# A change to a kernel

A Trainium2 kernel in raw Bass. Each change is traced through the code before it is run; then its result is given, and at the end why.

## The inputs

From the reference program:

~~~python
kernel_name = 'mk_seq_postln_d1_jaxref_r4_a7640d'
_drawn_inputs = setup_inputs
def setup_inputs(seed: int=0):
    np.random.seed(seed)
    _w = jnp.asarray
    def _L0_attn_setup():
        import jax, jax.numpy as jnp
        import numpy as np
        B, S, D, H = (2, 512, 512, 16)
        HD = D // H
        key = jax.random.key(seed)
        kx, kq, kk, kv, ko = jax.random.split(key, 5)
        scale = 1.0 / np.sqrt(D)
        return {'x': jax.random.normal(kx, (B, S, D), dtype=jnp.float32), 'wq': jax.random.normal(kq, (D, D), dtype=jnp.float32) * scale, 'wk': jax.random.normal(kk, (D, D), dtype=jnp.float32) * scale, 'wv': jax.random.normal(kv, (D, D), dtype=jnp.float32) * scale, 'wo': jax.random.normal(ko, (D, D), dtype=jnp.float32) * scale}
    _L0_attn_in = _L0_attn_setup()
    def _L0_ffn_setup():
        import jax, jax.numpy as jnp
        import numpy as np
        RANK = 64
        SCALING = 1.0 / RANK
        TEMPERATURE = 1.0
        key = jax.random.key(seed)
        k_x, k_a, k_b, k_w = jax.random.split(key, 4)
        B_, S, D = (4, 512, 512)
        E, R, O = (8, RANK, 512)
        x = jax.random.normal(k_x, (B_, S, D), dtype=jnp.float32)
        A = jax.random.normal(k_a, (E, R, D), dtype=jnp.float32) * (1.0 / np.sqrt(D))
        Bw = jax.random.normal(k_b, (E, O, R), dtype=jnp.float32) * 0.02
        Wr = jax.random.normal(k_w, (E, D), dtype=jnp.float32) * (1.0 / np.sqrt(D))
        br = jnp.zeros((E,), dtype=jnp.float32)
        return {'x': x, 'A': A, 'B': Bw, 'Wr': Wr, 'br': br}
    _L0_ffn_in = _L0_ffn_setup()
    _d = {'L0_attn_x': _L0_attn_in['x'], 'L0_attn_wq': _L0_attn_in['wq'], 'L0_attn_wk': _L0_attn_in['wk'], 'L0_attn_wv': _L0_attn_in['wv'], 'L0_attn_wo': _L0_attn_in['wo'], 'L0_ffn_A': _L0_ffn_in['A'], 'L0_ffn_B': _L0_ffn_in['B'], 'L0_ffn_Wr': _L0_ffn_in['Wr'], 'L0_ffn_br': _L0_ffn_in['br']}
    _x0 = _d['L0_attn_x']
    _d['L0_attn_x'] = jax.random.normal(jax.random.fold_in(jax.random.key(seed), 1), (4, 1024, 512), dtype=_x0.dtype)
    del _x0
    return _d
def setup_inputs(seed=0):
    import zlib
    import numpy as np
    out = dict(_drawn_inputs(seed))
    spreads = {'L0_ffn_br': (0.0, 0.8)}
    factors = {'L0_ffn_A': 8.0, 'L0_ffn_B': 8.0, 'L0_ffn_Wr': 8.0}
    for name, (base, spread) in spreads.items():
        noise = np.random.default_rng([zlib.crc32(name.encode()), seed]).standard_normal(out[name].shape)
        drawn = base * np.exp(spread * noise) if base else spread * noise
        out[name] = jnp.asarray(drawn.astype(out[name].dtype))
    for name, factor in factors.items():
        out[name] = (out[name] * factor).astype(out[name].dtype)
    return out
~~~

## The kernel

This version passes the check below. Parts that the changes do not touch are left out, as marked.

~~~python
from contextlib import ExitStack
import concourse.bass as bass
from concourse import mybir
def build_attention_lora_moe_block(nc, xT, x, wqT, wkT, wvT, woT, aT, bT, wrT, br, out):
    f32, f32r = mybir.dt.float32, mybir.dt.float32r
    ALU, ACT, AX = mybir.AluOpType, mybir.ActivationFunctionType, mybir.AxisListType
    D, TOK = xT.shape
    B, S, _ = x.shape
    E = br.shape[1]
    R = aT.shape[1] // E
    HD = 32
    H = D // HD
    KT = D // 128
    KB = S // 128
    PAIRS = H // 2
    QUADS = H // 4
    UNITS = 2 * KB
    HALVES = 2 * UNITS
    SLOTS = B * PAIRS
    LAST = SLOTS - 1
    MAXES = 4 * KB
    ADDS = UNITS - 2
    KS = 3 * HD + 2
# ... lines 24 to 35 stand in the diff
        return [(kind, KB * b + first + m) for m in range(n)]
    def expert_pieces(b, fill):
        fill = list(fill)
        some = [len(fill) * (n + 1) // (KB + 2) - len(fill) * n // (KB + 2) for n in range(KB + 2)]
        def take(n):
            return [fill.pop(0) for _ in range(some[n])]
        at = KB * b
        pieces = [("t1", at)] + take(0) + [("lg", at), ("h", at), ("t1", at + 1)] + take(1) + [("t2", at)]
        for t in range(KB):
            if t + 1 < KB:
                pieces += [("lg", at + t + 1), ("h", at + t + 1)]
            pieces += ([("z", at + t)] if t + 1 < KB else [])
            if t + 2 < KB:
                pieces.append(("t1", at + t + 2))
            if t + 1 < KB:
                pieces.append(("t2", at + t + 1))
# ... lines 52 to 58 stand in the diff
            until = total * sum(rooms[:room + 1]) / sum(rooms)
            while n < len(pieces) and (room + 1 == len(rooms) or spent + size[n] / 2 <= until):
                out[-1].append(pieces[n])
# ... lines 62 to 117 stand in the diff
    CLOSING += [("t1", FIRST), ("lg", FIRST), ("h", FIRST), ("t1", FIRST + 1), ("lg", FIRST + 1)]
# ... lines 119 to 127 left out
    NORM, NORMS = {}, []
    for batch in range(B):
        for kind in ("o", "z"):
# ... lines 131 to 136 left out
    def ends(half, kind):
        return [n for k, n in ENDS.get(half, ()) if k == kind]
    ctx = ExitStack()
# ... lines 140 to 158 stand in the diff
        yT, hm, hmT = sb("yT", [128, D]), sb("hm", [128, E * R]), sb("hmT", [128, E * R])
        mxc, mm = sb("mxc", [128, 2, MAXES]), sb("mm", [128, 2, KB])
        mrow = sb("mrow", [2 * KB, 2, 128], f32r)
        ident, ones, rank = sb("ident", [128, 128]), sb("ones", [128, 32]), sb("rank", [128, E])
# ... lines 163 to 167 left out
        eq, eqm, gate = sb("eq", [128, E]), sb("eqm", [128, 1]), sb("gate", [128, E])
        sc, mx, w = [ps(f"sc{i}") for i in range(2)], [ps(f"mx{i}") for i in range(NMX)], [ps(f"w{i}") for i in range(2)]
# ... lines 170 to 177 stand in the diff
        m_loaded = sem("m_loaded")
# ... lines 179 to 185 stand in the diff
        stats_done, mv_done, dev_step, nmr_done = sem("stats_done"), sem("mv_done"), sem("dev_step"), sem("nmr_done")
        y_done, t1_ready, yT_done = sem("y_done"), sem("t1_ready"), sem("yT_done")
        lg_ready, lg_copied, h_ready = sem("lg_ready"), sem("lg_copied"), sem("h_ready")
        nlmax_done, lexp_done, gate_step, hm_done = sem("nlmax_done"), sem("lexp_done"), sem("gate_step"), sem("hm_done")
# ... lines 190 to 196 stand in the diff
        ring = [w[len(ORDER) % 2], mx[0], mx[1], mx[2], sc[0], sc[1], w[1 - len(ORDER) % 2]]
        for n, piece in enumerate(CLOSING):
            late = CLOSING[n - 7] if n > 6 else ORDER[-2] if n == 0 else ORDER[-1] if n == 6 else None
            BANK["last", piece], BEFORE["last", piece] = ring[n % 7], late
        def stack(q, i):
            return (stack0[:, q % 3, :, :], stack1[:, q % 2, :, :])[i]
# ... lines 203 to 213 stand in the diff
            p, k = divmod(v, UNITS)
# ... lines 215 to 218 left out
        def _(sp):
            xT_v = xT.rearrange("(k p) t -> p k t", p=128)
            def load_x(b, c):
# ... lines 222 to 246 stand in the diff
                sp.wait_ge(lo_done, n + 1)
                sp.dma_start(qk_d[b, hi:hi + 2, 128 * g:128 * g + 128, 512 * c:512 * c + 512].rearrange("l d t -> d l t"),
                             split[:, n % 2, :, :].bitcast(f32)).then_inc(qk_stored[n % 2], 16)
            def load_stack(q, i):
                b, h = q // PAIRS, 2 * (q % PAIRS) + i
                for stored in qk_stored:
                    sp.wait_ge(stored, 16 * (2 * (q // 2) + 2))
                free = q - (3, 2)[i]
                if free >= 0:
                    sp.wait_ge(sc_ready, HALVES * (free + 1))
                for n, (k_part, q_part) in enumerate(((K_HI, Q_HI), (K_LO, Q_HI), (K_HI, Q_LO))):
                    sp.dma_start(stack(q, i)[HD * n:HD * n + HD, :, :].bitcast(f32),
                                 qk_d[b, k_part:q_part + 1:q_part - k_part, HD * h:HD * h + HD, :].rearrange("s d t -> d s t")) \
                        .then_inc((loaded0[q % 3], loaded1[q % 2])[i], 16)
            def load_max(q):
                sp.wait_ge(mx_done, TURN["max_t", q] + 1)
                for i in range(2):
                    for a in range(2):
# ... lines 265 to 271 stand in the diff
                    sp.dma_start(spread_s[HD * j:HD * j + HD, :], den_s[HD * j:HD * j + 1, :].rearrange("a (r t) -> a r t", t=16)) \
                        .then_inc(den_spread, 16)
            def store_rec(s):
                sp.wait_ge(rec_done, s + 1)
                sp.dma_start(den_d[s].rearrange("j (r t) -> (j r) t", t=16), spread_s[:, :]).then_inc(rec_stored, 16)
            def load_rden(s):
                sp.wait_ge(rec_stored, 16 * (s + 1))
                for j in range(4):
                    sp.dma_start(den_s[HD * j:HD * j + HD, :], den_d[s, j:j + 1, :].to_broadcast([HD, 512])).then_inc(rden_loaded, 16)
            def store(b, t, n=2):
                sp.wait_ge(out_done, KB * b + t + n)
# ... lines 283 to 327 stand in the diff
            sp.wait_ge(out_stored, 64 * B + 16)
        @block.gpsimd
        def _(pool):
# ... lines 331 to 335 left out
            pool.memset(mone[:, :], -1.0).then_inc(const_ready, 1)
# ... lines 337 to 359 stand in the diff
                pool.wait_ge(mv_done, group + 1)
                if group:
                    pool.wait_ge(nmr_done, group)
                pool.tensor_tensor(ve[:, 0:n], mv[:, g, 1], eps_s[:, 0:n], ALU.add).then_inc(dev_step, 1)
# ... lines 364 to 400 left out
        @block.tensor
# ... lines 402 to 434 stand in the diff
                                 start=(kt == 0 or only), stop=(kt == KT - 1))
                if kt == KT - 1:
                    done.then_inc(o_ready, 1)
# ... lines 438 to 449 left out
            def lg(n, _, bank):
                pe.wait_ge(yT_done, n + 1)
                for kt in range(KT):
                    done = pe.matmul(bank[:, 0:E], yT[:, 128 * kt:128 * kt + 128], wr_s[:, kt, :], start=(kt == 0), stop=(kt == KT - 1))
                done.then_inc(lg_ready, 1)
# ... lines 455 to 460 stand in the diff
            def t2(n, _, bank):
# ... lines 462 to 464 left out
                done.then_inc(t2_ready, 1)
            def z(n, kt, bank):
                if kt == 0:
                    pe.wait_ge(hmT_done, n + 1)
# ... lines 469 to 480 stand in the diff
                pe.wait_ge(comb_done, q + 1)
                turn = TURN["max_t", q]
                pe.wait_ge(mx_done, turn - NMX + 1)
                pe.transpose(mx[turn % NMX][0:2 * KB, 0:128], mm[:, :, :].rearrange("p i a -> p (i a)"), ident[:, :]).then_inc(mt_ready, 1)
            KIND = {"qk": qk, "v": v, "o": o, "part": part, "t1": t1, "lg": lg, "h": h, "t2": t2, "z": z, "den": den}
            def max_item(g):
                q, m = divmod(g, MAXES)
                i, qb, c = m // (2 * KB), m // 2 % KB, m % 2
                if m % (2 * KB) == 0:
                    pe.wait_ge((loaded0[q % 3], loaded1[q % 2])[i], 48 * (q // (3, 2)[i] + 1))
                if TURN[g] >= NMX:
                    pe.wait_ge(mx_done, TURN[g] - NMX + 1)
                pe.matmul(mx[TURN[g] % NMX][:, :], stack(q, i)[0:3 * HD, 1, 128 * qb:128 * qb + 128],
                          stack(q, i)[0:3 * HD, 0, 512 * c:512 * c + 512], start=True, stop=True).then_inc(mx_ready, 1)
# ... lines 495 to 503 left out
            def out_block(s, kb):
# ... lines 505 to 509 left out
                for c in range(2):
                    for i in range(2):
                        at, head = HD * (2 * c + i), 2 * (s % PAIRS) + i
                        done = pe.matmul(pv[at:at + HD, :], V[:, kb, HD * head:HD * head + HD],
                                         P[:, (UNITS * s + 2 * kb + i) % NP, 512 * c:512 * c + 512],
# ... lines 515 to 521 stand in the diff
                    max_t(n)
# ... lines 523 to 528 left out
            for half in range(HALVES * SLOTS):
# ... lines 530 to 539 stand in the diff
                    out_block(s, (k - 3) // 2)
# ... lines 541 to 546 left out
            for piece in CLOSING:
# ... lines 548 to 551 left out
                else:
                    for c in range(CHUNKS[kind]):
# ... lines 554 to 562 stand in the diff
                    act.wait_ge(add_done, adds_until(unit - NP))
                act.wait_ge(sc_ready, 2 * unit + c + 1)
                act.activation(P[:, unit % NP, 512 * c:512 * c + 512], sc[c][:, :], ACT.Exp).then_inc(exp_done, 1)
# ... lines 566 to 570 left out
            def copy_v(n):
# ... lines 572 to 574 left out
                act.activation(V[:, n % KB, :], BANK["v", n][:, :], ACT.Copy).then_inc(v_done, 1)
            def copy_out(s):
                act.wait_ge(pv_done, KB * (s + 1))
# ... lines 578 to 588 stand in the diff
                    act.wait_ge(m_loaded, 64 * q)
                act.activation(mrow[:, 0, :], mx[TURN["max_t", q] % NMX][0:2 * KB, 0:128], ACT.Copy).then_inc(mhi_done, 1)
# ... lines 591 to 603 left out
            def layer_norm(kind, n):
                b, t = divmod(n, KB)
# ... lines 606 to 614 stand in the diff
                    copy_max(n)
            for half in range(HALVES * SLOTS):
# ... lines 617 to 623 stand in the diff
                for kind, n in ENDS.get(half, ()):
# ... lines 625 to 628 left out
                    elif kind == "t1":
# ... lines 630 to 637 stand in the diff
                    for late in (6, 7):
                        for n in ends(half - late, kind):
# ... lines 640 to 646 stand in the diff
                    if t < 4:
# ... lines 648 to 660 left out
        def _(dve):
            def max_item(g):
                q, m = divmod(g, MAXES)
                dve.wait_ge(mx_ready, g + 1)
                dve.tensor_reduce(mxc[:, q % 2, m:m + 1], mx[TURN[g] % NMX][:, :], AX.X, ALU.max).then_inc(mx_done, 1)
                if m == MAXES - 1:
                    dve.wait_ge(mx_done, TURN[g] + 1)
                    if q:
                        dve.wait_ge(mt_ready, q)
                    dve.tensor_reduce(mm[:, :, :], mxc[:, q % 2, :].rearrange("p (i a c) -> p i a c", i=2, c=2), AX.X,
                                      ALU.max, negate=True).then_inc(comb_done, 1)
            def max_lo(q):
# ... lines 673 to 678 stand in the diff
                                  ALU.subtract).then_inc(lo_done, 1)
            def reciprocal(s):
                dve.wait_ge(den_spread, 64 * (s + 1))
# ... lines 682 to 693 stand in the diff
                                  pv_s[64 * c:64 * c + 64, LAST % 2, :], den_s[64 * c:64 * c + 64, :], ALU.mult).then_inc(norm_done, 1)
# ... lines 695 to 722 left out
            def largest_logit(n, bank):
# ... lines 724 to 730 stand in the diff
                dve.tensor_reduce(lmax[:, :], lsb[:, :], AX.X, ALU.max).then_inc(gate_step, 1)
            def gates(n):
                at = 5 * n
# ... lines 734 to 752 left out
            dve.memset(stack0[3 * HD:KS, :, 0, :].bitcast(f32), 1.0).then_inc(const_ready, 1)
            dve.memset(stack1[3 * HD:KS, :, 0, :].bitcast(f32), 1.0).then_inc(const_ready, 1)
            dve.memset(ones[:, :], 1.0).then_inc(const_ready, 1)
# ... lines 756 to 776 stand in the diff
                        lo_part(n)
# ... lines 778 to 785 left out
                    elif kind == "h":
# ... lines 787 to 793 stand in the diff
            for kind, n in CLOSING:
# ... lines 795 to 801 stand in the diff
                    add_attention(n, bank)
# ... lines 803 to 834 left out
~~~

## The check

Each version is built for the chip and then run in the instruction-level simulator with its race detector on. The run must end, and the outputs must be finite and agree with the reference within bounds. A version can fail by a data race, a semaphore race, a deadlock, NaN or inf, wrong values, a read of memory that it has not written, or a refusal by the build. The simulator fills memory that was never written with NaN and refuses most reads of bytes that still belong to an earlier tile.

## Change 1, to the kernel above

~~~diff
--- before.py
+++ after.py
@@ -24,12 +24,15 @@
     NP, NMX = 6, 3
     LEAD = 4
     MAX_AHEAD = MAXES + 2 * LEAD
+    MAX_AT = 26
     EPS, SCALING = 1e-5, 1.0 / R
     K_HI, K_LO, Q_HI, Q_LO = range(4)
-    QK_OF = ((0, 0), (1, 0), (0, 1), (1, 1))
+    QK_OF = ((0, 0), (0, 1), (1, 0), (1, 1))
+    SLICES = 2 * QUADS
     CHUNKS = {"qk": KT, "v": KT, "o": KT, "part": KT - 1, "h": KT, "z": KT, "t1": 1, "t2": 1, "lg": 1, "den": 1}
-    WEIGHT = {"t1": 2, "t2": 2, "lg": 4, "den": 0}
-    SEGMENTS = ((0, 10), (10, 26), (26, 32))
+    COST = {"qk": 13, "v": 13, "t1": 8, "t2": 8}
+    def cost(kind):
+        return COST.get(kind, 16)
     def qks(b, first, n):
         return [("qk", 16 * b + first + m) for m in range(n)]
     def tiles(kind, b, first, n):
@@ -52,7 +55,7 @@
             pieces += take(t + 2)
         return pieces + fill + [("z", at + KB - 1)]
     def spread(pieces, rooms):
-        size = [WEIGHT.get(kind, 4 * CHUNKS[kind]) for kind, _ in pieces]
+        size = [cost(kind) * CHUNKS[kind] for kind, _ in pieces]
         total, spent, out, n = sum(size), 0, [], 0
         for room in range(len(rooms)):
             out.append([])
@@ -62,56 +65,63 @@
                 spent += size[n]
                 n += 1
         return out
-    PLAN = {}
+    PLAN, FROM, SPLIT_AT = {}, {}, {}
     for batch in range(B):
         at, final = PAIRS * batch, batch + 1 == B
         if batch == 0:
-            PLAN[at] = (qks(0, 8, 1), qks(0, 9, 2), qks(0, 11, 1))
-            PLAN[at + 1] = (qks(0, 12, 1), qks(0, 13, 2), qks(0, 15, 1))
+            PLAN[at], PLAN[at + 1], PLAN[at + 2] = qks(0, 7, 3), qks(0, 10, 3), qks(0, 13, 3)
+            PLAN[at + 3], FROM[at + 3] = qks(1, 0, 1), 25
+            for n in range(3):
+                PLAN[at + 4 + n] = qks(1, 1 + 5 * n, 5)
+            PLAN[at + 7] = tiles("v", 1, 0, 4)
         else:
-            PLAN[at] = (tiles("v", batch, 4, 2), tiles("v", batch, 6, 2) + tiles("o", batch - 1, 0, 1), tiles("o", batch - 1, 1, 1))
-            PLAN[at + 1] = (tiles("o", batch - 1, 2, 2), tiles("o", batch - 1, 4, 3), tiles("o", batch - 1, 7, 1))
-        fill = qks(batch + 1, 0, 14) if not final else []
-        pieces = expert_pieces(batch - 1, fill) if batch else fill
-        rooms = ([2, 3, 1] if batch else [0, 4, 2]) + [2, 3, 1] * 4
-        parts_of = spread(pieces, rooms)
-        for n in range(5):
-            PLAN[at + 2 + n] = tuple(parts_of[3 * n:3 * n + 3])
-        PLAN[at + 7] = (tiles("part", 0, 0, 2), tiles("part", 0, 2, 3), tiles("part", 0, 5, 1)) if final else \
-            (qks(batch + 1, 14, 2), tiles("v", batch + 1, 0, 3), tiles("v", batch + 1, 3, 1))
-    OPENING = qks(0, 0, 4) + tiles("v", 0, 0, 8) + qks(0, 4, 1) + [("max_t", 0)] + qks(0, 5, 3)
-    EARLY, left = {}, MAX_AHEAD
-    for kind, n in tiles("v", 0, 3, 5) + qks(0, 4, 4):
+            PLAN[at] = tiles("v", batch, 4, 4) + tiles("o", batch - 1, 0, 2)
+            PLAN[at + 1] = tiles("o", batch - 1, 2, 6)
+            fill = qks(batch + 1, 0, 13) if not final else []
+            for n, pieces in enumerate(spread(expert_pieces(batch - 1, fill), [1] * 5)):
+                PLAN[at + 2 + n] = pieces
+            PLAN[at + 7] = tiles("part", 0, 0, 6) if final else qks(batch + 1, 13, 3) + tiles("v", batch + 1, 0, 4)
+        if not final:
+            SPLIT_AT[batch + 1] = at + (1 if batch else 3)
+    OPENING = qks(0, 0, 4) + tiles("v", 0, 0, 8) + qks(0, 4, 1) + [("max_t", 0)] + qks(0, 5, 2)
+    EARLY, left = {}, MAXES
+    for kind, n in tiles("v", 0, 3, 5) + qks(0, 4, 1):
         for c in range(CHUNKS[kind]):
-            EARLY[kind, n, c] = min(left, 1 + (c < 3))
+            EARLY[kind, n, c] = min(left, 1 + (c != 1))
             left -= EARLY[kind, n, c]
     AT, ENDS = {}, {}
     ORDER = [piece for piece in OPENING if piece[0] != "max_t"]
     for s in range(SLOTS):
-        for segment, (begin, end) in enumerate(SEGMENTS):
-            pieces = list(PLAN[s][segment])
-            pinned = [("den", s - 1)] if segment == 1 and s else []
-            chunks = [(kind, n, c) for kind, n in pieces for c in range(CHUNKS[kind])]
-            size = [WEIGHT.get(kind, 4) for kind, _, _ in chunks]
-            spent = 0
-            for piece in pinned:
-                AT.setdefault(HALVES * s + begin, []).append((*piece, 0))
-                ENDS.setdefault(HALVES * s + begin, []).append(piece)
-            for (kind, n, c), weight in zip(chunks, size):
-                half = HALVES * s + begin + int((end - begin) * (spent + weight / 2) / sum(size))
-                AT.setdefault(half, []).append((kind, n, c))
-                if c + 1 == CHUNKS[kind]:
-                    ENDS.setdefault(half, []).append((kind, n))
-                spent += weight
-            ORDER += pinned + pieces
+        chunks = [(kind, n, c) for kind, n in PLAN[s] for c in range(CHUNKS[kind])]
+        begin, spent, total = FROM.get(s, 0), 0, sum(cost(kind) for kind, _, _ in chunks)
+        for kind, n, c in chunks:
+            half = HALVES * s + begin + int((HALVES - begin) * (spent + cost(kind) / 2) / total)
+            AT.setdefault(half, []).append((kind, n, c))
+            if c + 1 == CHUNKS[kind]:
+                ENDS.setdefault(half, []).append((kind, n))
+            spent += cost(kind)
+        ORDER += PLAN[s]
+    ITEMS, made = {}, MAXES
+    for half in range(HALVES * SLOTS):
+        until = half + 1 + MAX_AHEAD if half >= HALVES else MAXES + (half + 1) * MAX_AHEAD // HALVES
+        ITEMS[half] = range(made, min(until, MAXES * SLOTS))
+        made = max(made, min(until, MAXES * SLOTS))
+    def second(s):
+        return s % 2 == 1 and (s < PAIRS - 1 or s > PAIRS * (B - 1))
+    def den_at(s):
+        return 10 if second(s) != second(s - 1) or s % PAIRS == 2 else 6
     TURN, turn = {}, 0
-    for step in range(-MAX_AHEAD, HALVES * SLOTS):
-        if step == 0:
-            TURN["max_t", 0], turn = turn, turn + 1
-        if step + MAX_AHEAD < MAXES * SLOTS:
-            TURN[step + MAX_AHEAD], turn = turn, turn + 1
-        if step >= 0 and step % HALVES == SEGMENTS[2][0] and step // HALVES < LAST:
-            TURN["max_t", step // HALVES + 1], turn = turn, turn + 1
+    for g in range(MAXES):
+        TURN[g], turn = turn, turn + 1
+    TURN["max_t", 0], turn = turn, turn + 1
+    for half in range(HALVES * SLOTS):
+        s, h = divmod(half, HALVES)
+        for g in ITEMS[half]:
+            TURN[g], turn = turn, turn + 1
+        if h == MAX_AT and s < LAST:
+            TURN["max_t", s + 1], turn = turn, turn + 1
+        if s and h == den_at(s):
+            TURN["den", s - 1], turn = turn, turn + 1
     TURNS = turn
     FIRST = KB * (B - 1)
     CLOSING = [("part", KB - 2), ("den", LAST), ("part", KB - 1)] + [("o", FIRST + t) for t in range(KB)]
@@ -140,19 +150,26 @@
     with ctx:
         def sb(name, shape, dt=f32):
             return ctx.enter_context(nc.sbuf_tensor(name, shape, dt))
+        def twins(name, shape):
+            with nc.sbuf_tensor(name + "_f", shape, f32) as plain:
+                pass
+            return plain, sb(name, shape, f32r)
         def ps(name):
             return ctx.enter_context(nc.psum_tensor(name, [128, 512], f32))
         def sem(name):
             return ctx.enter_context(nc.semaphore(name))
         qk_d = nc.dram_tensor("qk_parts", (B, 4, D, S), f32).ap()
+        wqk_d = nc.dram_tensor("wqk_parts", (SLICES, 128, 2, KT * 128), f32).ap()
+        wv_d = nc.dram_tensor("wv_parts", (128, 2, KT, D), f32).ap()
         den_d = nc.dram_tensor("den_parts", (SLOTS, 4, 512), f32).ap()
-        wqk_s = sb("wqk_s", [128, 2, 2, KT, 128])
-        wv_s, wo_s, b_s = (sb(n, [128, KT, D]) for n in ("wv_s", "wo_s", "b_s"))
-        a_s, wr_s, br_s = sb("a_s", [128, KT, E * R]), sb("wr_s", [128, KT, E]), sb("br_s", [128, E])
-        xT_s = sb("xT_s", [128, KT, S])
+        wqk_s = sb("wqk_s", [128, 2, 2, KT, 128], f32r)
+        (wide_f, wide), wo_s = twins("wide", [128, 2, KT, D]), sb("wo_s", [128, KT, D])
+        a_s, b_s = wide_f[:, 0, :, :], wide_f[:, 1, :, :]
+        wr_s, br_s = sb("wr_s", [128, KT, E]), sb("br_s", [128, E])
+        xT_f, xT_s = twins("xT_s", [128, 2, KT, S])
         split = sb("split", [128, 2, 2, 512], f32r)
         stack0, stack1 = sb("stack0", [128, 3, 2, S], f32r), sb("stack1", [128, 2, 2, S], f32r)
-        V, P, Psum = sb("V", [128, KB, D]), sb("P", [128, NP, S]), sb("Psum", [128, 2, 2, S])
+        V, P, Psum = sb("V", [128, KB, D]), sb("P", [128, NP, S]), sb("Psum", [128, 2, S])
         attT = sb("attT", [128, KT, S])
         pv_s, den_s, spread_s = sb("pv_s", [128, 2, 512]), sb("den_s", [128, 512]), sb("spread_s", [128, 16])
         r = sb("r", [128, KB, D])
@@ -170,8 +187,11 @@
         pv = ps("pv")
         const_ready, ident_zero = sem("const_ready"), sem("ident_zero")
         x_loaded, r_loaded = [sem(f"x_loaded{i}") for i in range(2)], sem("r_loaded")
+        x_hi, x_lo = sem("x_hi"), sem("x_lo")
+        first_raw, rest_raw, slice_hi, slice_lo, slices_stored = (sem(n) for n in ("first_raw", "rest_raw", "slice_hi", "slice_lo", "slices_stored"))
         wqk_loaded = [sem(f"wqk_loaded{i}") for i in range(2)]
-        wv_loaded, tail_loaded = sem("wv_loaded"), sem("tail_loaded")
+        wv_raw, wv_hi, wv_lo, wv_stored, wv_loaded = (sem(n) for n in ("wv_raw", "wv_hi", "wv_lo", "wv_stored", "wv_loaded"))
+        ab_loaded, tail_loaded = sem("ab_loaded"), sem("tail_loaded")
         qk_ready, hi_done, lo_done, qk_stored = sem("qk_ready"), sem("hi_done"), sem("lo_done"), [sem(f"qk_stored{i}") for i in range(2)]
         v_ready, v_done = sem("v_ready"), sem("v_done")
         loaded0, loaded1 = [sem(f"loaded0_{i}") for i in range(3)], [sem(f"loaded1_{i}") for i in range(2)]
@@ -179,7 +199,7 @@
         mx_ready, mx_done, comb_done = sem("mx_ready"), sem("mx_done"), sem("comb_done")
         mt_ready, mhi_done = sem("mt_ready"), sem("mhi_done")
         sc_ready, exp_done, pv_done, pv_copied = sem("sc_ready"), sem("exp_done"), sem("pv_done"), sem("pv_copied")
-        add_done, den_done, den_copied = sem("add_done"), sem("den_done"), sem("den_copied")
+        add_done, den_done = sem("add_done"), sem("den_done")
         den_spread, rec_done, rec_stored, rden_loaded = sem("den_spread"), sem("rec_done"), sem("rec_stored"), sem("rden_loaded")
         norm_done = sem("norm_done")
         part_ready, part_added, o_ready, o_added = sem("part_ready"), sem("part_added"), sem("o_ready"), sem("o_added")
@@ -190,7 +210,7 @@
         t2_ready, hmT_done, z_ready, z_added = sem("t2_ready"), sem("hmT_done"), sem("z_ready"), sem("z_added")
         out_done, out_stored = sem("out_done"), sem("out_stored")
         FREED_BY = {"qk": lo_done, "v": v_done, "o": o_added, "part": part_added, "h": hm_done, "z": z_added, "t1": yT_done,
-                    "t2": hmT_done, "lg": lg_copied, "den": den_copied}
+                    "t2": hmT_done, "lg": lg_copied}
         BANK, BEFORE = {}, {}
         for n, piece in enumerate(ORDER):
             BANK[piece], BEFORE[piece] = w[n % 2], ORDER[n - 2] if n > 1 else None
@@ -203,11 +223,25 @@
         def tokens(tensor, b, t, n):
             return tensor.rearrange("b s d -> (b s) d")[S * b + 128 * t:S * b + 128 * (t + n), :] \
                 .rearrange("(t p) d -> p t d", p=128)
-        x_tail = xT_s[:, :, :].rearrange("p k (a d) -> p (k a) d", d=D)
+        x_tail = xT_f[:, 0, :, :].rearrange("p k (a d) -> p (k a) d", d=D)
+        att_flat = attT[:, :, :].rearrange("p k t -> p (k t)")
+        def sums(s):
+            if not second(s):
+                return Psum[:, :, :]
+            if s < PAIRS:
+                return r[:, 0:4, :].rearrange("p (i a) d -> p i (a d)", i=2)
+            return xT_f[:, 1, 0:2, :]
+        def raw_slice(j):
+            g, kind = j // 2, j % 2
+            return r[:, KT * kind:KT * kind + KT, 128 * g:128 * g + 128]
+        def slice_parts(j):
+            if j < 2:
+                return [wqk_s[:, j, n, :, :] for n in range(2)]
+            return [att_flat[:, 512 * j:512 * j + 512].bitcast(f32r).rearrange("p (k n) -> p k n", n=128), raw_slice(j).bitcast(f32r)]
         def res(b):
             return x_tail if b + 1 == B else r[:, :, :]
         def den_half(s):
-            return HALVES * (s + 1) + SEGMENTS[1][0]
+            return HALVES * (s + 1) + den_at(s + 1)
         def norm_half(s):
             return HALVES * (s + 2) + 4 if s % PAIRS == 0 else den_half(s) + 8
         def adds_until(v):
@@ -222,25 +256,40 @@
                 if b and c == 0:
                     sp.wait_ge(qk_ready, 16 * b)
                     sp.wait_ge(v_ready, KB * b)
-                sp.dma_start(xT_s[:, :, 512 * c:512 * c + 512], xT_v[:, :, S * b + 512 * c:S * b + 512 * c + 512]) \
-                    .then_inc(x_loaded[c], 16)
+                sp.dma_start(xT_f[:, 1, :, 512 * c:512 * c + 512],
+                             xT_v[:, :, S * b + 512 * c:S * b + 512 * c + 512]).then_inc(x_loaded[c], 16)
             def load_res(b):
                 if b + 1 == B:
                     sp.wait_ge(qk_ready, 16 * B)
                     sp.wait_ge(v_ready, KB * B)
                 elif b:
                     sp.wait_ge(out_stored, 64 * b)
+                else:
+                    sp.wait_ge(den_done, PAIRS - 2)
                 sp.dma_start(res(b), tokens(x, b, 0, KB)).then_inc(r_loaded, 16)
+            def load_raw(part):
+                for kind, source in enumerate((wqT, wkT)):
+                    sp.dma_start(r[:, KT * kind:KT * kind + KT, part], source.rearrange("(k p) n -> p k n", p=128)[:, :, part]) \
+                        .then_inc(rest_raw, 16)
+            def store_slice(j):
+                sp.wait_ge(slice_lo, j + 1)
+                for n, half in enumerate(slice_parts(j)):
+                    sp.dma_start(wqk_d[j, :, n, :].rearrange("p (k n) -> p k n", n=128), half.bitcast(f32)).then_inc(slices_stored, 16)
             def load_weights(j):
-                if j > 1:
-                    sp.wait_ge(qk_ready, 4 * (j - 1))
-                elif j:
-                    sp.wait_ge(x_loaded[0], 16)
-                g = j % QUADS
-                for n, source in enumerate((wqT, wkT)):
-                    sp.dma_start(wqk_s[:, j % 2, n, :, :],
-                                 source.rearrange("(k p) n -> p k n", p=128)[:, :, 128 * g:128 * g + 128]) \
-                        .then_inc(wqk_loaded[j % 2], 16)
+                sp.wait_ge(qk_ready, 2 * (j - 1))
+                if j < SLICES:
+                    sp.wait_ge(slices_stored, 32 * SLICES)
+                sp.dma_start(wqk_s[:, j % 2, :, :, :].bitcast(f32).rearrange("p a k n -> p (a k n)"),
+                             wqk_d[j % SLICES].rearrange("p a n -> p (a n)")).then_inc(wqk_loaded[j % 2], 16)
+            def load_ab(b):
+                sp.wait_ge(v_ready, KB * (b + 1))
+                if b == 1:
+                    sp.wait_ge(wv_stored, 16)
+                for s, d in ((a_s, aT), (b_s, bT)):
+                    sp.dma_start(s, d.rearrange("(k p) n -> p k n", p=128)).then_inc(ab_loaded, 16)
+            def load_wv(b):
+                sp.wait_ge(z_ready, KB * (b - 1))
+                sp.dma_start(wide[:, :, :, :].bitcast(f32), wv_d).then_inc(wv_loaded, 16)
             def store_qk(n):
                 b, g, (kind, c) = n // 16, n % 16 // 4, QK_OF[n % 4]
                 hi = (Q_HI, K_HI)[kind]
@@ -265,7 +314,7 @@
                         sp.dma_start(stack(q, i)[3 * HD + a:3 * HD + a + 1, 1, :].bitcast(f32).rearrange("a (r t) -> a r t", t=128),
                                      mrow[KB * i:KB * i + KB, a, :].bitcast(f32)).then_inc(m_loaded, 16)
             def spread_den(s):
-                sp.wait_ge(den_copied, s + 1)
+                sp.wait_ge(mx_done, TURN["den", s] + 1)
                 if s:
                     sp.wait_ge(rec_done, s)
                 for j in range(4):
@@ -283,45 +332,53 @@
                 sp.dma_start(tokens(out, b, t, n), res(b)[:, t:t + n, :]).then_inc(out_stored, 16)
             load_x(0, 0)
             load_x(0, 1)
-            load_weights(1)
+            sp.wait_ge(x_loaded[0], 16)
+            load_raw(slice(128, D))
             for n in range(4):
                 store_qk(n)
             for q in range(2):
                 for i in range(2):
                     load_stack(q, i)
-            load_weights(2)
+            for j in range(SLICES):
+                store_slice(j)
+            for j in range(2, 4):
+                load_weights(j)
+            sp.wait_ge(wv_lo, KT)
+            sp.dma_start(wv_d, wide[:, :, :, :].bitcast(f32)).then_inc(wv_stored, 16)
             store_qk(4)
             load_max(0)
-            for n in range(5, 8):
+            for n in range(5, 7):
                 store_qk(n)
-            load_weights(3)
             for half in range(HALVES * SLOTS):
                 s, h = divmod(half, HALVES)
                 b, p = divmod(s, PAIRS)
                 for n in ends(half - 2, "qk"):
                     store_qk(n)
-                    if n % 4 == 3 and n // 4 + 2 < QUADS * B:
-                        load_weights(n // 4 + 2)
+                    if n % 2 and n // 2 + 2 < SLICES * B:
+                        load_weights(n // 2 + 2)
                 for n in ends(half - 10, "z"):
                     if n % 2:
                         store(n // KB, n % KB - 1)
+                if h == (0 if s else 14) and s + 2 < SLOTS:
+                    load_stack(s + 2, 0)
                 if h == 0:
-                    if s + 2 < SLOTS:
-                        load_stack(s + 2, 0)
                     if s and s + 1 < SLOTS:
                         load_stack(s + 1, 1)
-                if h == 2 and p == (1 if b else 2):
-                    if b + 1 < B:
-                        load_x(b + 1, 0)
-                        load_x(b + 1, 1)
-                    else:
-                        load_res(b)
+                if h == 2 and SPLIT_AT.get(b + 1) == s:
+                    load_x(b + 1, 0)
+                    load_x(b + 1, 1)
+                if h == 2 and p == 1 and b + 1 == B:
+                    load_res(b)
+                if h == 24 and p == 0 and b:
+                    load_ab(b)
+                if h == 2 and p == 7 and 0 < b < B - 1:
+                    load_wv(b + 1)
                 if h == 16 and p == 7 and b < B - 1:
                     load_res(b)
                 for after, job in ((1, spread_den), (3, store_rec), (4, load_rden)):
-                    if s and h == SEGMENTS[1][0] + after:
+                    if s and h == den_at(s) + after:
                         job(s - 1)
-                if h == SEGMENTS[2][0] + 1 and s < LAST:
+                if h == MAX_AT + 1 and s < LAST:
                     load_max(s + 1)
             for t, n in NORMS[NORM["z", FIRST]:]:
                 store(B - 1, t, n)
@@ -337,23 +394,28 @@
             pool.memset(eps_s[:, :], EPS).then_inc(const_ready, 1)
             pool.wait_ge(const_ready, CONSTS)
             pool.wait_ge(x_loaded[0], 16)
-            pool.dma_start(wv_s[:, :, :], wvT.rearrange("(k p) n -> p k n", p=128)).then_inc(wv_loaded, 16)
+            pool.dma_start(b_s, wvT.rearrange("(k p) n -> p k n", p=128)).then_inc(wv_raw, 16)
             pool.wait_ge(qk_ready, 5)
-            for s, d in ((wo_s, woT), (a_s, aT), (b_s, bT), (wr_s, wrT)):
+            for s, d in ((wo_s, woT), (wr_s, wrT)):
                 pool.dma_start(s[:, :, :], d.rearrange("(k p) n -> p k n", p=128)).then_inc(tail_loaded, 16)
             pool.dma_start(br_s[:, :], br.to_broadcast([128, E])).then_inc(tail_loaded, 16)
             def add(s, k):
                 unit, i = UNITS * s + k, k % 2
                 pool.wait_ge(exp_done, 2 * unit + 2)
                 if k < 4:
-                    if s > 1:
-                        pool.wait_ge(den_done, s - 1)
-                    pool.tensor_tensor(Psum[:, s % 2, i, :], P[:, (unit - 2) % NP, :], P[:, unit % NP, :],
-                                       ALU.add).then_inc(add_done, 1)
+                    if k == 2:
+                        before = [q for q in range(s) if second(q) == second(s)]
+                        if before:
+                            pool.wait_ge(den_done, before[-1] + 1)
+                        if s == 1:
+                            pool.wait_ge(slices_stored, 32 * SLICES)
+                        if s == PAIRS * (B - 1) + 1:
+                            pool.wait_ge(qk_ready, 16 * B)
+                            pool.wait_ge(v_ready, KB * B)
+                    pool.tensor_tensor(sums(s)[:, i, :], P[:, (unit - 2) % NP, :], P[:, unit % NP, :], ALU.add).then_inc(add_done, 1)
                 else:
                     pool.wait_ge(add_done, ADDS * s + k - 3)
-                    pool.tensor_tensor(Psum[:, s % 2, i, :], Psum[:, s % 2, i, :], P[:, unit % NP, :],
-                                       ALU.add).then_inc(add_done, 1)
+                    pool.tensor_tensor(sums(s)[:, i, :], sums(s)[:, i, :], P[:, unit % NP, :], ALU.add).then_inc(add_done, 1)
             def deviation(group):
                 first, n = NORMS[group]
                 g = slice(first, first + n)
@@ -402,33 +464,43 @@
         def _(pe):
             def begin(piece, last):
                 late = BEFORE["last", piece] if last else BEFORE[piece]
-                if late:
+                if late and late[0] == "den":
+                    pe.wait_ge(rec_done, LAST + 4)
+                elif late:
                     pe.wait_ge(FREED_BY[late[0]], late[1] + 1)
                 return BANK["last", piece] if last else BANK[piece]
+            def three(bank, weights, moving, kt):
+                for n, (i, j) in enumerate(((0, 0), (0, 1), (1, 0))):
+                    done = pe.matmul(bank[:, :], weights[i], moving[j], start=(kt == 0 and n == 0), stop=(kt == KT - 1 and n == 2))
+                return done
             def qk(n, kt, bank):
-                (kind, c), j = QK_OF[n % 4], n // 4
-                if kt == 0:
-                    pe.wait_ge(x_loaded[c], 16 * (n // 16 + 1))
-                    if n % 4 == 0:
-                        pe.wait_ge(wqk_loaded[j % 2], 32 * (j // 2 + 1))
-                done = pe.matmul(bank[:, :], wqk_s[:, j % 2, kind, kt, :], xT_s[:, kt, 512 * c:512 * c + 512],
-                                 start=(kt == 0), stop=(kt == KT - 1))
+                (kind, c), j, b = QK_OF[n % 4], n // 2, n // 16
+                if b == 0 or kt == 0:
+                    pe.wait_ge(x_lo, 2 * KT * b + KT * c + (KT if b else kt + 1))
+                if kt == 0 and n % 2 == 0:
+                    if j < 2:
+                        pe.wait_ge(slice_lo, j + 1)
+                    else:
+                        pe.wait_ge(wqk_loaded[j % 2], 16 * (j // 2))
+                done = three(bank, [wqk_s[:, j % 2, i, kt, :] for i in range(2)],
+                             [xT_s[:, i, kt, 512 * c:512 * c + 512] for i in range(2)], kt)
                 if kt == KT - 1:
                     done.then_inc(qk_ready, 1)
             def v(n, kt, bank):
-                kb = n % KB
+                b, kb = divmod(n, KB)
                 if kt == 0:
-                    pe.wait_ge(x_loaded[kb // 4], 16 * (n // KB + 1))
-                    if n == 0:
-                        pe.wait_ge(wv_loaded, 16)
-                done = pe.matmul(bank[:, :], xT_s[:, kt, 128 * kb:128 * kb + 128], wv_s[:, kt, :],
-                                 start=(kt == 0), stop=(kt == KT - 1))
+                    pe.wait_ge(x_lo, 2 * KT * b + KT * (kb // 4 + 1))
+                    if b > 1:
+                        pe.wait_ge(wv_loaded, 16 * (b - 1))
+                if n == 0:
+                    pe.wait_ge(wv_lo, kt + 1)
+                done = three(bank, [xT_s[:, i, kt, 128 * kb:128 * kb + 128] for i in range(2)], [wide[:, i, kt, :] for i in range(2)], kt)
                 if kt == KT - 1:
                     done.then_inc(v_ready, 1)
             def o(n, kt, bank, only=False):
                 t = n % KB
                 if kt == 0 and n == 0:
-                    pe.wait_ge(tail_loaded, 80)
+                    pe.wait_ge(tail_loaded, 48)
                 if t == 0:
                     pe.wait_ge(norm_done, 2 * PAIRS * (n // KB + 1))
                 done = pe.matmul(bank[:, :], attT[:, kt, 128 * t:128 * t + 128], wo_s[:, kt, :],
@@ -455,6 +527,7 @@
             def h(n, kt, bank):
                 if kt == 0:
                     pe.wait_ge(yT_done, n + 1)
+                    pe.wait_ge(ab_loaded, 32 * min(n // KB + 1, B - 1))
                 done = pe.matmul(bank[:, :], yT[:, 128 * kt:128 * kt + 128], a_s[:, kt, :], start=(kt == 0), stop=(kt == KT - 1))
                 if kt == KT - 1:
                     done.then_inc(h_ready, 1)
@@ -469,12 +542,15 @@
                 done = pe.matmul(bank[:, :], hmT[:, 128 * kt:128 * kt + 128], b_s[:, kt, :], start=(kt == 0), stop=(kt == KT - 1))
                 if kt == KT - 1:
                     done.then_inc(z_ready, 1)
-            def den(s, _, bank):
+            def den(s, _, bank=None):
+                if bank is None:
+                    bank = mx[TURN["den", s] % NMX]
+                    pe.wait_ge(mx_done, TURN["den", s] - NMX + 1)
                 pe.wait_ge(add_done, ADDS * (s + 1))
                 for c in range(2):
                     for i in range(2):
                         at = HD * (2 * c + i)
-                        done = pe.matmul(bank[at:at + HD, :], ones[:, :], Psum[:, s % 2, i, 512 * c:512 * c + 512],
+                        done = pe.matmul(bank[at:at + HD, :], ones[:, :], sums(s)[:, i, 512 * c:512 * c + 512],
                                          start=True, stop=True)
                 done.then_inc(den_done, 1)
             def max_t(q):
@@ -515,7 +591,7 @@
                                          start=(kb == 0), stop=(kb == KB - 1))
                 done.then_inc(pv_done, 1)
             pe.wait_ge(const_ready, CONSTS)
-            early = iter(range(MAX_AHEAD))
+            early = iter(range(MAXES))
             for piece in OPENING:
                 kind, n = piece
                 if kind == "max_t":
@@ -530,10 +606,12 @@
                 unit, c = divmod(half, 2)
                 s, k = divmod(unit, UNITS)
                 score(unit, c)
-                if half + MAX_AHEAD < MAXES * SLOTS:
-                    max_item(half + MAX_AHEAD)
-                if half % HALVES == SEGMENTS[2][0] and s < LAST:
+                for g in ITEMS[half]:
+                    max_item(g)
+                if half % HALVES == MAX_AT and s < LAST:
                     max_t(s + 1)
+                if s and half % HALVES == den_at(s):
+                    den(s - 1, 0)
                 if c == 1 and k == 1 and s:
                     out_block(s - 1, KB - 1)
                 if c == 1 and k % 2 == 1 and k >= 3:
@@ -554,9 +632,23 @@
                         KIND[kind](n, c, bank)
         @block.scalar
         def _(act):
-            for n, source in enumerate((wqT, wkT)):
-                act.dma_start(wqk_s[:, 0, n, :, :], source.rearrange("(k p) n -> p k n", p=128)[:, :, 0:128]) \
-                    .then_inc(wqk_loaded[0], 16)
+            for kind, source in enumerate((wqT, wkT)):
+                act.dma_start(r[:, KT * kind:KT * kind + KT, 0:128], source.rearrange("(k p) n -> p k n", p=128)[:, :, 0:128]) \
+                    .then_inc(first_raw, 16)
+            def x_high(b, m):
+                c, kt = divmod(m, KT)
+                act.wait_ge(x_loaded[c], 16 * (b + 1))
+                act.activation(xT_s[:, 0, kt, 512 * c:512 * c + 512], xT_f[:, 1, kt, 512 * c:512 * c + 512],
+                               ACT.Copy).then_inc(x_hi, 1)
+            def slice_high(j):
+                if j < 2:
+                    act.wait_ge(first_raw, 32)
+                else:
+                    act.wait_ge(rest_raw, 32)
+                act.activation(slice_parts(j)[0], raw_slice(j), ACT.Copy).then_inc(slice_hi, 1)
+            def wv_high(kt):
+                act.wait_ge(wv_raw, 16)
+                act.activation(wide[:, 0, kt, :], wide_f[:, 1, kt, :], ACT.Copy).then_inc(wv_hi, 1)
             def exp(unit, c):
                 if c == 0 and unit >= NP:
                     act.wait_ge(pv_done, (unit - NP) // 2 + 1)
@@ -578,11 +670,6 @@
                 if s > 1:
                     act.wait_ge(norm_done, 2 * (s - 1))
                 act.activation(pv_s[:, s % 2, :], pv[:, :], ACT.Copy).then_inc(pv_copied, 1)
-            def copy_den(s, bank):
-                act.wait_ge(den_done, s + 1)
-                if s:
-                    act.wait_ge(norm_done, 2 * s)
-                act.activation(den_s[:, :], bank[:, :], ACT.Copy).then_inc(den_copied, 1)
             def copy_max(q):
                 act.wait_ge(mt_ready, q + 1)
                 if q:
@@ -606,9 +693,19 @@
                 act.wait_ge(nmr_done, NORM[kind, n] + 1)
                 act.activation(res(b)[:, t, :], res(b)[:, t, :], ACT.Identity, bias=nmr[:, t:t + 1],
                                scale=rstd[:, t:t + 1]).then_inc(out_done if kind == "z" else y_done, 1)
+            slice_high(0)
+            for m in range(2 * KT):
+                x_high(0, m)
+            slice_high(1)
             for kind, n in OPENING:
                 if kind == "qk":
                     hi_part(n)
+                    if n == 1:
+                        for kt in range(KT):
+                            wv_high(kt)
+                    elif n == 3:
+                        for j in range(2, SLICES):
+                            slice_high(j)
                 elif kind == "v":
                     copy_v(n)
                 else:
@@ -617,7 +714,7 @@
                 unit, c = divmod(half, 2)
                 s, k = divmod(unit, UNITS)
                 exp(unit, c)
-                if half % HALVES == SEGMENTS[2][0] and s < LAST:
+                if half % HALVES == MAX_AT and s < LAST:
                     copy_max(s + 1)
                 if c == 1 and k == 1 and s:
                     copy_out(s - 1)
@@ -630,8 +727,9 @@
                         copy_yT(n, BANK[kind, n])
                     elif kind == "t2":
                         copy_hmT(n, BANK[kind, n])
-                    elif kind == "den":
-                        copy_den(n, BANK[kind, n])
+                b, m = s // PAIRS, half % HALVES - 10
+                if SPLIT_AT.get(b + 1) == s and m >= 0 and m % 2 == 0 and m // 2 < 2 * KT:
+                    x_high(b + 1, m // 2)
                 for n in ends(half - 2, "lg"):
                     softmax_sum(n)
                 for kind in ("o", "z"):
@@ -640,7 +738,6 @@
                             if n % 2:
                                 layer_norm(kind, n - 7 + late)
             copy_out(LAST)
-            copy_den(LAST, BANK["last", ("den", LAST)])
             for kind, n in CLOSING:
                 t = n % KB
                 if kind == "t1":
@@ -673,6 +770,23 @@
                 dve.wait_ge(mhi_done, q + 1)
                 dve.tensor_tensor(mrow[:, 1, :], mx[TURN["max_t", q] % NMX][0:2 * KB, 0:128], mrow[:, 0, :].bitcast(f32),
                                   ALU.subtract).then_inc(mx_done, 1)
+            def x_low(b, m):
+                c, kt = divmod(m, KT)
+                at = slice(512 * c, 512 * c + 512)
+                dve.wait_ge(x_hi, 2 * KT * b + m + 1)
+                dve.tensor_tensor(xT_s[:, 1, kt, at], xT_f[:, 1, kt, at], xT_s[:, 0, kt, at].bitcast(f32), ALU.subtract).then_inc(x_lo, 1)
+            def slice_low(j):
+                high, low = slice_parts(j)
+                dve.wait_ge(slice_hi, j + 1)
+                dve.tensor_tensor(low, raw_slice(j), high.bitcast(f32), ALU.subtract).then_inc(slice_lo, 1)
+            def wv_low(kt):
+                dve.wait_ge(wv_hi, kt + 1)
+                dve.tensor_tensor(wide[:, 1, kt, :], wide_f[:, 1, kt, :], wide[:, 0, kt, :].bitcast(f32), ALU.subtract).then_inc(wv_lo, 1)
+            def copy_den(s):
+                dve.wait_ge(den_done, s + 1)
+                if s:
+                    dve.wait_ge(norm_done, 2 * s)
+                dve.tensor_copy(den_s[:, :], mx[TURN["den", s] % NMX][:, :]).then_inc(mx_done, 1)
             def lo_part(n):
                 dve.wait_ge(hi_done, n + 1)
                 dve.tensor_tensor(split[:, n % 2, 1, :], BANK["qk", n][:, :], split[:, n % 2, 0, :].bitcast(f32),
@@ -682,12 +796,13 @@
                 if s:
                     dve.wait_ge(rec_stored, 16 * s)
                 dve.reciprocal(spread_s[:, :], spread_s[:, :]).then_inc(rec_done, 1)
-            def last_normalise(c):
+            def last_normalise(c, bank):
                 p = PAIRS - 1
-                dve.wait_ge(den_copied, SLOTS)
                 if c == 0:
+                    dve.wait_ge(den_done, SLOTS)
+                    dve.wait_ge(norm_done, 2 * LAST)
                     for n in range(4):
-                        dve.reciprocal(den_s[:, 128 * n:128 * n + 128], den_s[:, 128 * n:128 * n + 128]).then_inc(rec_done, 1)
+                        dve.reciprocal(den_s[:, 128 * n:128 * n + 128], bank[:, 128 * n:128 * n + 128]).then_inc(rec_done, 1)
                     dve.wait_ge(rec_done, LAST + 4)
                     dve.wait_ge(pv_copied, SLOTS)
                 dve.tensor_tensor(attT[64 * (p % 2):64 * (p % 2) + 64, p // 2, 512 * c:512 * c + 512],
@@ -724,7 +839,7 @@
                 at = 5 * n
                 dve.wait_ge(lg_ready, n + 1)
                 if n == 0:
-                    dve.wait_ge(tail_loaded, 80)
+                    dve.wait_ge(tail_loaded, 48)
                 dve.tensor_tensor(lsb[:, :], bank[:, 0:E], br_s[:, :], ALU.add).then_inc(lg_copied, 1)
                 dve.wait_ge(lg_copied, n + 1)
                 dve.tensor_reduce(nlmax[:, :], lsb[:, :], AX.X, ALU.max, negate=True).then_inc(nlmax_done, 1)
@@ -756,21 +871,36 @@
             for e in range(E):
                 dve.memset(rank[:, e:e + 1], float(E - e)).then_inc(const_ready, 1)
             dve.wait_ge(const_ready, CONSTS)
-            early = iter(range(MAX_AHEAD))
+            early = iter(range(MAXES))
+            slice_low(0)
+            for m in range(2 * KT):
+                x_low(0, m)
+            slice_low(1)
             for kind, n in OPENING:
                 for c in range(CHUNKS.get(kind, 0)):
                     for _ in range(EARLY.get((kind, n, c), 0)):
                         max_item(next(early))
                 if kind == "qk":
                     lo_part(n)
+                    if n == 1:
+                        for kt in range(KT):
+                            wv_low(kt)
+                    elif n == 3:
+                        for j in range(2, SLICES):
+                            slice_low(j)
                 if kind == "max_t":
                     max_lo(n)
             for half in range(HALVES * SLOTS):
                 s, h = divmod(half, HALVES)
-                if half + MAX_AHEAD < MAXES * SLOTS:
-                    max_item(half + MAX_AHEAD)
-                if h == SEGMENTS[2][0] and s < LAST:
+                for g in ITEMS[half]:
+                    max_item(g)
+                if h == MAX_AT and s < LAST:
                     max_lo(s + 1)
+                if s and h == den_at(s):
+                    copy_den(s - 1)
+                b, m = s // PAIRS, h - 11
+                if SPLIT_AT.get(b + 1) == s and m >= 0 and m % 2 == 0 and m // 2 < 2 * KT:
+                    x_low(b + 1, m // 2)
                 for kind, n in ENDS.get(half - 1, ()):
                     bank = BANK[kind, n]
                     if kind == "qk":
@@ -787,7 +917,7 @@
                         masked(n, bank)
                 for n in ends(half - 3, "lg"):
                     gates(n)
-                if s and h == SEGMENTS[1][0] + 3:
+                if s and h == den_at(s) + 3:
                     reciprocal(s - 1)
             for t in ends(HALVES * SLOTS - 1, "part"):
                 add_part(t, BANK["part", t])
@@ -795,7 +925,7 @@
                 bank = BANK["last", (kind, n)]
                 if kind == "den":
                     for c in range(2):
-                        last_normalise(c)
+                        last_normalise(c, bank)
                 elif kind == "part":
                     add_part(n, bank)
                 elif kind == "o":
~~~

### Trace

1. Hunks in order.
 - Planner: MAX_AT, COST, SLICES; QK_OF reordered; PLAN, ITEMS, TURN, den_at rebuilt; the opening now holds qk 0–6.
 - Buffers: `twins` for wide and xT_s; a_s and b_s become halves of `wide`; Psum halves; wqk_s becomes f32r hi/lo.
 - Semaphores: x_hi, x_lo, slice_hi, slice_lo, slices_stored, wv_*, ab_loaded added; den_copied removed.
 - Helpers: sums, raw_slice, slice_parts borrow r, attT and xT_f.
 - SP: load_raw, store_slice, load_weights per slice, load_ab, load_wv, new loop triggers.
 - Pool: raw wv load, sums(s) adds.
 - PE: `three` matmuls, new waits, den in the mx ring.
 - ACT: raw weight DMAs, high halves; copy_den moves to DVE.
 - DVE: low halves, copy_den, last_normalise from PSUM.

2. Space. Before: wqk_s 8192, wv/wo/b 24576, a_s 8192, xT_s 16384, Psum 16384 = 73728 bytes per partition. After: wqk_s 8192, wide 16384, wo_s 8192, xT_s 32768, Psum 8192 = 73728. The new total equals the old.

3. Does splitting x race with its own source? `x_low` reads `xT_f[:, 1, kt, at]` and writes `xT_s[:, 1, kt, at]`, the same bytes at the same offsets, after `dve.wait_ge(x_hi, 2 * KT * b + m + 1)`. ACT's read of those bytes is therefore finished. PE's first read waits x_lo: for n=0, kt=0 it asks for 1, for n=1 it asks for KT+1. Both match m = 4c+kt.

4. Slices 0 and 1. `slice_parts(j)` for j<2 is wqk_s[:, j, 0..1]; ACT writes the high half and DVE the low half. PE waits `slice_lo` at 1 for n=0 and 2 for n=2. DVE runs slice_low(0), eight x_low, slice_low(1), so those values arrive before any lo_part is needed.

5. Slices 2 to 7 use attT columns 512j to 512j+511 (last 3584..4095, of 4096) and r. After `store_slice` for all eight, slices_stored reaches 8·32 = 256. `load_weights` for j<8 waits 256, so slot 0 is not overwritten while its store still reads it. Pool's first use of r as sums waits the same 256 at s=1.

6. Early max items. Chunks of v 3–7 take 2,1,2,2 each; four pieces give 28, the fifth 2,1,1,0, total 32. That equals `range(MAXES)`, so turns 0..31 are items and max_t 0 is turn 32.

7. Weight reloads: is every slice j ≥ 2 loaded once, in order? The opening calls
 `for j in range(2, 4): load_weights(j)`
 so j=2 increments wqk_loaded[0] to 16 and j=3 increments wqk_loaded[1] to 16. Afterwards SP runs `store_qk(4)`, `load_max(0)` and `for n in range(5, 7): store_qk(n)`, with no load among them. The old explicit `load_weights(3)` after that loop is removed.

8. In the main loop the trigger is
 `for n in ends(half - 2, "qk"):` … `if n % 2 and n // 2 + 2 < SLICES * B: load_weights(n // 2 + 2)`.
 The slice loaded after n is n//2+2, so j=4 belongs to n=5, j=5 to n=7, j=6 to n=9. ENDS is filled only from PLAN, in `for kind, n, c in chunks`. PLAN[0] is `qks(0, 7, 3)`, i.e. n=7, 8, 9. Piece n=5 lies in OPENING (`qks(0, 5, 2)` = 5, 6) and is never in ENDS. So no call has j=4. The whole stretch of SP code from the first load_x through the main loop is printed, so no hidden call can stand there.

9. Consequence at qk n=8. PE computes j = 8//2 = 4, and at kt=0 with n even runs
 `pe.wait_ge(wqk_loaded[j % 2], 16 * (j // 2))`, which is wqk_loaded[0] ≥ 32. Only j=2 has incremented that semaphore, so it holds 16. ACT's old DMAs that also incremented wqk_loaded[0] are gone; their replacements increment first_raw.

10. Can a later load supply the missing 16? The next even j is 6, called after `store_qk(9)`. That store waits lo_done ≥ 10, which needs qk 9, which stands after qk 8 in PE's program. load_weights(6) further waits `qk_ready` ≥ 10. Every route runs through PE passing n=8. load_weights(5), after n=7, raises wqk_loaded[1], not [0].

11. When? PLAN[0] has 12 equal chunks over 32 halves; n=7 chunk 3 falls at int(32·3.5/12) = 9, n=8 chunk 0 at int(32·4.5/12) = 12. PE thus stops at half 12 of slot 0. Scores for later halves then never come, ACT's exp waits on sc_ready, Pool on exp_done, DVE on mx_ready, and SP stops at a wait such as lo_done.

12. Could the opening fail sooner? v(0) waits wv_lo, fed by pool's raw load into b_s after x_loaded[0]. qk 4 waits wqk_loaded[0] ≥ 16, met by j=2; qk 6 waits wqk_loaded[1] ≥ 16, met by j=3, whose own wait is qk_ready ≥ 4. store_qk(4) precedes the load_max wait of 33 turns. The opening runs through.

13. Remaining places. Stack 2 part 0 is loaded at half 14, after qk 7's store at half 11; its first max item (g=64) is at half 26. wide is refilled by load_ab after v_ready KB·(b+1), and by load_wv after all earlier z's. copy_den(s-1) waits norm_done 2(s-1), and den_at is 10 where the norm is delayed to half 4 of that slot. These orders hold on the printed lines; some Pool lines are left out.

14. Weighing. The missing load of slice 4 is certain on every schedule and stops PE in the first slot, before any output. No earlier refusal, race or bad read was found in the printed lines. The forecast is that the run hangs with PE waiting for wqk_loaded[0] to reach 32 while it holds 16.

Verdict before the run: it deadlocks (chance of passing: 3 in 100).

### Result

The version deadlocked.

~~~text
DeadlockException: Deadlock detected!
simulate(): machine quiescent with 26 timeline(s) still parked — deadlock:
  core 0 I-11669: parked on SemWait { wait: SyncWait { sync_type: semaphore, id: 139, ant_name: Some("sc_ready"), wait_mode: sem_ge_imm, wait_value: Some(14), wait_reg: None }, receive_overhead_ns: 8 }
  core 0 I-1313: parked on SemWait { wait: SyncWait { sync_type: semaphore, id: 140, ant_name: Some("exp_done"), wait_mode: sem_ge_imm, wait_value: Some(14), wait_reg: None }, receive_overhead_ns: 8 }
  core 0 I-139: parked on SemWait { wait: SyncWait { sync_type: semaphore, id: 123, ant_name: Some("lo_done"), wait_mode: sem_ge_imm, wait_value: Some(9), wait_reg: None }, receive_overhead_ns: 0 }
  core 0 I-15728: parked on SemWait { wait: SyncWait { sync_type: semaphore, id: 134, ant_name: Some("mx_ready"), wait_mode: sem_ge_imm, wait_value: Some(49), wait_reg: None }, receive_overhead_ns: 7 }
[cut]
~~~

## Trying a fix

Steps 8 to 10 found this fault. The message parks the SP store on lo_done 9, ACT on sc_ready 14, Pool on exp_done 14 and DVE on mx_ready 49; PE's line falls in the cut. The repair supplies `load_weights(4)` for opening piece 5.

~~~diff
--- before.py
+++ after.py
@@ -350,4 +350,5 @@
             for n in range(5, 7):
                 store_qk(n)
+            load_weights(4)
             for half in range(HALVES * SLOTS):
                 s, h = divmod(half, HALVES)
~~~

The added load waits for `qk_ready` 6, reached by qk 5 in the opening, so nothing still reads slot 0, and it raises `wqk_loaded[0]` to 32 before qk 8. Slices 5 to 31 follow the main loop's odd pieces 7 to 59. The space total is unchanged. The risk is a later fault that the early stop hid, in the borrowed buffers or in left-out lines; the printed counts of ab_loaded, x_lo and den_done agree, so a pass is more likely. Chance of passing: 82 in 100.

The patched version passed the check.

The pass confirms that the missing load was the only fault that the check could find; the patched version was not run on a chip. The patch cures the fault and keeps the whole change. The new call stands behind `store_qk(6)`, which waits for `lo_done` 7, so slice 4 is asked for later than its own wait, `qk_ready` 6, requires. The call could also stand directly behind the store of piece 5.

## Why change 1 failed

The deciding rule comes from the code: a wait for at least a count hangs when the increments already issued, together with those that can still be issued without that wait having passed, do not reach the count. Loads issued on finished pieces of the planned loop leave out every piece that stands in OPENING. After the change the odd pieces 1, 3 and 5 there stand for slices 2, 3 and 4, and each of these slices needs an explicit load; slice 4 had none. Before the change, pieces 3 and 7 stood there, and `load_weights(2)` and `load_weights(3)` were the explicit loads for them. A chip would hang too (not run); the Trainium skill's page "Debugging Trainium Hangs" names unsatisfiable semaphore waits.

The trace in hindsight. The forecast was right. Steps 7 to 10 decided it: they listed the slice loads, found none for j = 4, and showed that the j = 6 load cannot help. Step 11 placed the stop at half 12, which the message bears out. The result also settles that the opening runs through, as step 12 says, and that the failure comes in slot 0. Step 13 rested partly on left-out Pool lines; the patched version, which changes nothing there, passed, which bears those orders out in the simulator only.

To carry over. When a prefetch is triggered by finished pieces and the pieces are moved between an opening list and a planned loop, list for every slice index which statement issues its load, and compare each wait value with the increments that can be issued without that wait having passed.
